# A change to a kernel

A Trainium2 kernel in raw Bass. Each change is traced through the code before it is run; then its result is given, and at the end why.

## The inputs

From the reference program:

~~~python
kernel_name = 'mk_sandwich_d1_jaxref_r8_84cd4a'
~~~

The reference program's inputs, by name, type and shape:

~~~text
L0_attn_x: float32 [8, 512, 128]
L0_attn_norm_g: float32 [128]
L0_attn_norm_b: float32 [128]
L0_attn_Wq: float32 [128, 1024]
L0_attn_Wkv: float32 [128, 2048]
L0_attn_q_scale: float32 [64]
L0_attn_k_scale: float32 [64]
L0_attn_null_kv: float32 [16, 4, 64]
L0_attn_Wout: float32 [1024, 128]
L0_ffn_weight: float32 [128, 128]
L0_ffn_bias: float32 [128]
~~~

## The kernel

This version passes the check below. Parts that the changes do not touch are left out, as marked.

~~~python
from contextlib import ExitStack
import concourse.bass as bass
from concourse import mybir
F32 = mybir.dt.float32
F32R = mybir.dt.float32r
ALU = mybir.AluOpType
ACT = mybir.ActivationFunctionType
AX = mybir.AxisListType
B, N, DIM = 8, 512, 128
# ... lines 10 to 19 stand in the diff
KEYS = N + NNULL
BOUND = 64.0
DIST = 384 + N + NNULL
EPS = 1e-5
Q0 = [max(0, 128 * kt - NNULL) for kt in range(KT)]
# ... lines 25 to 46 stand in the diff
def group_of(u):
    return ("q", u + 2) if u % 2 == 0 else ("k", u + 3)
# ... lines 49 to 68 left out
TURN = 2
class Body:
    def __init__(self, b, first=False, last=False):
        self.b, self.first, self.last = b, first, last
        self.uses = bank_uses(first, last)
# ... lines 74 to 83 left out
        before = self.before[bank]
        return self.start[bank] - (len(before) - before.index((key[0], key[1] + self.shift)))
    def w(self, *key):
        bank = next(i for i, uses in enumerate(self.uses) if key in uses)
        return self._at(bank, key), bank
# ... lines 89 to 92 left out
    def n(self, *key):
        return self._at(TURN, key)
# ... lines 95 to 102 left out
    def pair(self, v):
        return self.b * PAIRS + v
class Prologue(Body):
    def __init__(self):
        self.b, self.first, self.last = -1, False, False
        self.uses, self.start = USES_PRO, [0] * 3
    def late(self, u):
        return len(USES_PRO[1])
class Tail(Body):
    def __init__(self):
        last = Body(B - 1, last=True)
        self.b, self.first, self.last = B - 1, False, True
        self.uses, self.before, self.shift = USES_TAIL, last.uses, 0
        self.start = [s + len(u) for s, u in zip(last.start, last.uses)]
def every_batch(eng, prologue, body, tail):
    prologue(Prologue())
    body(Body(0, first=True))
    with eng.Fori(1, B - 1) as b:
        body(Body(b))
    body(Body(B - 1, last=True))
    tail(Tail())
def wait_apart(eng, sem, value, carrier):
# ... lines 125 to 132 stand in the diff
    maxima = nc.dram_tensor("maxima", (B * PAIRS, 2, N), F32, kind="Internal").ap()
    v_ends = nc.dram_tensor("v_ends", (B, NNULL, H * DH), F32, kind="Internal").ap()
    with ExitStack() as ctx:
        def sb(name, shape, dt=F32):
            return ctx.enter_context(nc.sbuf_tensor(name, shape, dt))
# ... lines 138 to 141 left out
        def sem(name):
            return ctx.enter_context(nc.semaphore(name))
        ident = sb("ident", [128, 128])
        ones2 = sb("ones2", [128, 128])
        ones_sb = sb("ones", [128, 128])
        eps_sb = sb("eps", [128, 1])
        ones = ones_sb[:, 0:DH]
# ... lines 149 to 160 left out
        var, lnv, rstd = sb("var", [128, TT]), sb("lnv", [128, TT]), sb("rstd", [128, TT])
        fstats, fmv = sb("fstats", [128, TT, 6]), sb("fmv", [128, TT, 2])
        flnv, frstd = sb("flnv", [128, TT]), sb("frstd", [128, TT])
        xln, xn = sb("xln", [128, TT, DIM]), sb("xn", [128, TT, DIM])
# ... lines 165 to 170 stand in the diff
        endsT = split("endsT", [128, ENDS])
        xnT = split("xnT", [128, N])
        k_hi, k_lo = split("k", [128, PAIRS, KEYS])
        q_hi, q_lo = [[sb(f"q_{part}{s}", [128, N], F32R) for s in range(2)] for part in ("hi", "lo")]
# ... lines 175 to 180 stand in the diff
        qn, kn = [sb(name, [128, TT, 256]) for name in ("qn", "kn")]
        probs_sb = [sb(f"probs{s}", [128, 2, PW]) for s in range(2)]
        probs = [[t[:, h, :] for h in range(2)] for t in probs_sb]
        added = [[sb(f"added{s}{h}", [128, QN[1]]) for h in range(2)] for s in range(2)]
        heads = sb("heads", [128, PAIRS, N])
# ... lines 186 to 193 left out
        wd_sb, xd, xdT, xnT_f, out_sb = g_y[:, 0:128], g_y[:], flat(u_sb), flat(tmp), g_s
        ps_scores = psum("ps_scores", [128, 4, 512])
        ps_heads = psum("ps_heads", [128, 512])
        ps_work = psum("ps_work", [128, 3, 512])
        ident_in, consts_in, late_in = sem("ident_in"), sem("consts_in"), sem("late_in")
        weights_in = [sem(f"weights_in{i}") for i in range(3)]
        rows_in, rows_late, wout_in = sem("rows_in"), sem("rows_late"), sem("wout_in")
        x_loaded, x1_loaded, out_stored = sem("x_loaded"), sem("x1_loaded"), sem("out_stored")
        cleared = sem("cleared")
        w_high, w_low, w_v_low, gb_in = sem("w_high"), sem("w_low"), sem("w_v_low"), sem("gb_in")
        work_filled = [sem(f"work_filled{i}") for i in range(3)]
        work_evacuated = [sem(f"work_evacuated{i}") for i in range(3)]
# ... lines 206 to 212 left out
        scored, exped = sem("scored"), sem("exped")
        masked_early, masked = sem("masked_early"), sem("masked")
        adding, summed = sem("adding"), sem("summed")
        weighted, headed = sem("weighted"), sem("headed")
        y_summed = sem("y_summed")
# ... lines 218 to 225 left out
        wd_ready, null_ready = sem("wd_ready"), sem("null_ready")
        qk_scaled = sem("qk_scaled")
# ... lines 228 to 235 stand in the diff
        s_var, s_rstd, s_turn, s_turned = sem("s_var"), sem("s_rstd"), sem("s_turn"), sem("s_turned")
        s_features, s_projected = sem("s_features"), sem("s_projected")
# ... lines 238 to 259 left out
        N_CONST, N_LATE, N_ROWS = 5, 3, 4
        HALF = [slice(0, DH), slice(DH, 128)]
        BIAS = [slice(0, PAD + 1), slice(DH, DH + PAD + 1)]
        block = ctx.enter_context(nc.Block())
        @block.sync
        def _(sp):
# ... lines 266 to 290 left out
            def search():
                nulls = null_kv.rearrange("h c (d a) -> h c d a", a=1)
                sp.dma_start(s_dist, c_dist).then_inc(s_dist_in, 16)
                def one_pair(b, u, i):
# ... lines 295 to 304 left out
                    for half in range(2):
                        sp.dma_start(maxima[bass.ds(i, 1), half].rearrange("a (t p) -> p (a t)", p=128),
                                     s_neg[:, TT * half:TT * half + TT], allow_slow_non_contiguous=True).then_inc(s_stored, 16)
# ... lines 308 to 311 left out
                sp.dma_start(one(out_t, b), out_sb[:].rearrange("p (t d) -> p t d", d=DIM)).then_inc(out_stored, 16)
            def store_ends(c, k):
# ... lines 314 to 327 stand in the diff
                load_x1(0)
            def body(c):
# ... lines 330 to 343 stand in the diff
            def tail(c):
                for k in range(2):
                    sp.wait_ge(out_ready, B + k)
                    sp.dma_start(out_t[B - 1, :, 2 * k:2 * k + 2, :],
                                 out_sb[:, 256 * k:256 * k + 256].rearrange("p (t d) -> p t d", d=DIM)).then_inc(out_stored, 16)
                sp.wait_ge(out_stored, 16 * (B + 1))
            every_batch(sp, prologue, body, tail)
        @block.gpsimd
        def _(pool):
            pool.memset(eps_sb[:], EPS).then_inc(eps_set, 1)
            null4 = null_kv.rearrange("(u a) (n c) d -> c a n d u", a=2, c=2)
            for half in range(2):
                for n in range(NNULL):
                    pool.dma_start(null_k[HALF[half], :, n], null4[0, half, n], allow_slow_non_contiguous=True) \
                        .then_inc(null_in, 16)
            pool.memset(null_v[:], 0.0).then_inc(cleared, 1)
# ... lines 360 to 366 stand in the diff
                for half in range(2):
                    pool.dma_start(q_rows[s][BIAS[half], :], c_qrows).then_inc(loaded, 16)
                    pool.dma_start(k_rows[BIAS[half], pairs.start * KEYS:pairs.stop * KEYS],
                                   c_krows[half, :, pairs].rearrange("r u n -> r (u n)")).then_inc(loaded, 16)
            def mask(c, u, j):
                for half in range(2):
                    p = probs[u % 2][half]
                    wait_apart(pool, exped, c.b * (PAIRS * 2 * NC) + (u * NC + j) * 2 + half + 1, pool_waited)
                    if j == 0:
                        pool.affine_select(out=p[:, 0:Q0[1]], in_=p[:, 0:Q0[1]], compare_op=ALU.is_ge, fill=0.0,
                                           base=NNULL, pattern=[[1, Q0[1]]], channel_multiplier=-1)
                    for kt in CHUNKS[j]:
                        if kt > 0:
                            width = min(128, QN[kt])
                            tk = p[:, PCOL[kt]:PCOL[kt] + width]
                            last = pool.affine_select(out=tk, in_=tk, compare_op=ALU.is_ge, fill=0.0,
                                                      base=0, pattern=[[1, width]], channel_multiplier=-1)
                    if j == 1:
# ... lines 385 to 390 stand in the diff
                for half in range(2):
                    p, a = probs[u % 2][half], added[u % 2][half]
                    pool.wait_ge(masked_early, c.pair(u) * 2 + half + 1)
                    pool.tensor_tensor(a[:], p[:, Q0[1]:N], p[:, PCOL[1]:PCOL[1] + QN[1]], ALU.add).then_inc(adding, 1)
            def add_rest(c, u):
                for half in range(2):
                    p, a = probs[u % 2][half], added[u % 2][half]
# ... lines 398 to 404 stand in the diff
                pool.wait_ge(s_stored, S_ROUNDS * 32)
                pool.wait_ge(rows_in, 16 * N_ROWS)
                pool.wait_ge(rows_late, 16 * N_ROWS)
            large_flag = if_large(pool, search)
            def set_rows(c, v):
                if not isinstance(c, Prologue):
                    wait_apart(pool, scored, (c.pair(v) - 1) * 2 * NC, pool_waited)
                with pool.If(large_flag > 0):
                    for half in range(2):
                        row = DH * half + MAX_ROW
                        pool.dma_start(q_rows[v % 2][row:row + 1, :], maxima[bass.ds(c.pair(v), 1), half]).then_inc(max_in, 16)
                    wait_apart(pool, max_in, c.pair(v) * 32 + 32, pool_waited)
# ... lines 417 to 421 left out
            def body(c):
                for u in STEPS:
# ... lines 424 to 429 stand in the diff
                    mask(c, u, 1)
                    add_first(c, u)
# ... lines 432 to 437 stand in the diff
            act.preload_act_table_set("natural_log_exp_and_others")
            def search():
                def one_pair(b, u, i):
                    for k in range(2):
# ... lines 442 to 444 left out
                        act.activation(rstd[:], lnv[:], ACT.Exp, scale=-0.5).then_inc(s_rstd, 1)
# ... lines 446 to 448 left out
                    act.activation(s_kr[:, 0:NNULL], ps_work[:, 0, 0:NNULL], ACT.Ln).then_inc(s_ln, 1)
                    act.wait_ge(s_ln, i * 3 + 3)
                    act.activation(s_qr, s_qr, ACT.Exp, scale=-0.5)
                    act.activation(s_kr, s_kr, ACT.Exp, scale=-0.5).then_inc(s_roots, 1)
                each_pair(act, one_pair)
            if_large(act, search)
            def exps(c, u, j):
                p0, v = PCOL[CHUNKS[j][0]], u % PAIRS
                k = (u * NC + j) * 2
# ... lines 458 to 463 stand in the diff
                if isinstance(c, Prologue) and u > 5:
                    act.wait_ge(early_filled, u - 5)
                    act.wait_ge(reduced, u - 5)
                    src = ps_scores[:, 2 * (u - 6):2 * (u - 6) + 2, :]
# ... lines 468 to 471 left out
            def roots(c, u):
# ... lines 473 to 475 left out
                act.activation(r_tok[:], ln_ss[:], ACT.Exp, scale=-0.5).then_inc(rooted, 1)
            def root_sum(c, v):
                n = c.n("sum", v)
                act.wait_ge(work_filled[TURN], n + 1)
                act.activation(r_s[:], ps_work[:, TURN, :], ACT.Ln).then_inc(work_evacuated[TURN], 1)
                act.wait_ge(work_evacuated[TURN], n + 1)
                act.activation(r_s[:], r_s[:], ACT.Exp, scale=-1.0).then_inc(root_ready, 1)
            def high_q(c, v):
                n, bank = c.w("qT", v)
# ... lines 485 to 490 stand in the diff
                act.wait_ge(work_filled[bank], n + 1)
                act.activation(k_hi[:, v % PAIRS, NNULL:NNULL + N], ps_work[:, bank, :], ACT.Copy).then_inc(k_high, 1)
            def rstd_of(ready, k, v, ln, ln_done, dst, done):
                act.wait_ge(ready, (k + 1) * TT)
                act.activation(ln[:], v[:, :, 1], ACT.Ln, bias=eps_sb[:, 0:1]).then_inc(ln_done, 1)
                act.wait_ge(ln_done, k + 1)
                act.activation(dst[:], ln[:], ACT.Exp, scale=-0.5).then_inc(done, 1)
            def high_x(c, k):
# ... lines 499 to 502 left out
                else:
                    act.activation(xnT_f, ps_work[:, bank, :], ACT.Identity, bias=b_sb[:, 0:1], scale=g_sb[:, 0:1]) \
                        .then_inc(work_evacuated[bank], 1)
                    act.wait_ge(work_evacuated[bank], n + 1)
                    act.activation(xnT[0][:], xnT_f, ACT.Copy).then_inc(x_high[1], 1)
            def evacuate_work(c, uses):
                for what, t in uses:
                    if what == "xT":
                        high_x(c, t)
                    if on_scalar(what, t):
                        n, bank = c.w(what, t)
# ... lines 514 to 521 stand in the diff
            def split_weights(k, parts):
                act.wait_ge(weights_in[k], 16)
                act.activation(parts[0][:], w_in[:, k, :], ACT.Copy).then_inc(w_high, 1)
# ... lines 525 to 598 left out
        def _(pe):
            def search():
                def one_pair(b, u, i):
                    pe.wait_ge(s_turn, i + 1)
                    for k, src in enumerate((xln, xn)):
                        for t in range(TT):
                            mm = pe.transpose(ps_work[:, k, 128 * t:128 * t + 128], src[:, t, :], ident[:])
# ... lines 606 to 628 left out
            def use_work(c, *key):
                n, bank = c.w(*key)
                if not (isinstance(n, int) and n < 1):
                    pe.wait_ge(work_evacuated[bank], n)
                return ps_work[:, bank, :]
            def filled(c, *key):
                return work_filled[c.w(*key)[1]]
# ... lines 636 to 639 left out
            def project(c, u):
                what, v = group_of(u)
                weights, src, lead = (w_q, xnT, 0) if what == "q" else (w_k, xlnT, NNULL)
                cols = slice(128 * (v % PAIRS), 128 * (v % PAIRS) + 256)
# ... lines 644 to 649 left out
                dst = ps_scores[:, 2 * (u - 6):2 * (u - 6) + 2, :] if early else ps_work[:, 0:2, :]
                for t in range(TT):
                    at = lead + 128 * t
                    o = dst[:, t // 2, 256 * (t % 2):256 * (t % 2) + 256]
                    mm = product(o, [x_[:, at:at + 128] for x_ in src], [w[:, cols] for w in weights])
                mm.then_inc(early_filled if early else work_filled[0], 1)
            def turn(c, what, v):
                src, col = (qn if what == "qT" else kn), 128 * (v % 2)
                scaled = step_of(what[0], v)
                if c.first and scaled < 0 or isinstance(c, Prologue) and scaled > 5:
                    pe.wait_ge(early_scaled, scaled % PAIRS - 5)
                else:
                    pe.wait_ge(work_evacuated[0], c.tok(scaled) + 1)
# ... lines 663 to 668 stand in the diff
                    pe.wait_ge(work_evacuated[TURN], c.n("qT", u) + 1)
                    if c.first and u == 1:
                        pe.wait_ge(rows_late, 16 * N_ROWS)
                    pe.wait_ge(rows_set, c.pair(u) + 1)
# ... lines 673 to 675 left out
                for kt in CHUNKS[j]:
                    at_keys = u * KEYS + 128 * kt
                    end = min(128 * kt + 128, KEYS)
                    tiles = [k_hi[:, u, 128 * kt:end], k_lo[:, u, 128 * kt:end],
                             k_hi[:, u, 128 * kt:end], k_rows[:, at_keys:at_keys + end - 128 * kt]]
                    parts = list(zip(tiles, (q_hi, q_hi, q_lo, q_rows), (HALF, HALF, HALF, BIAS)))
                    for n, (kk, qq, rows) in enumerate(parts):
                        for half in range(2):
# ... lines 684 to 699 stand in the diff
                    for half in range(2):
                        h0 = DH * (2 * (u % PAIRS) + half)
                        mm = pe.matmul(ps_heads[HALF[half], Q0[kt]:], v_sb[:, kt, h0:h0 + DH],
# ... lines 703 to 708 stand in the diff
                for half in range(2):
                    pe.matmul(o[HALF[half], 0:Q0[1]], ones, probs[u % 2][half][:, 0:Q0[1]], start=True, stop=True)
                for half in range(2):
                    mm = pe.matmul(o[HALF[half], Q0[1]:], ones, added[u % 2][half][:], start=True, stop=True)
                mm.then_inc(work_filled[TURN], 1)
            def end_values(c, k):
                o = use_work(c, "e", k)
                pe.wait_ge(ends_low, 1)
# ... lines 717 to 723 left out
            def transposes(o, src, done):
                for t in range(TT):
                    mm = pe.transpose(o[:, 128 * t:128 * t + 128], src(t), ident[:])
# ... lines 727 to 733 left out
            def add_out(o, t, pairs, shared=False):
                for v in pairs:
                    mm = pe.matmul(o, heads[:, v, 128 * t:128 * t + 128], wout_sb[:, v, :],
                                   start=(v == 0 and not (shared and t % 2)),
                                   stop=(v == PAIRS - 1 and not (shared and t % 2 == 0)))
# ... lines 739 to 744 stand in the diff
                mm.then_inc(filled(c, "y", k), 1)
            def turn_xd(c, b):
                pe.wait_ge(xd_ready, b + 1)
                transposes(use_work(c, "xd", 0), lambda t: xd[:, 128 * t:128 * t + 128], filled(c, "xd", 0))
            def linear(c):
                o = use_work(c, "f", 0)
                n, bank = c.w("xd", 0)
                pe.wait_ge(work_evacuated[bank], n + 1)
                for t in range(TT):
                    mm = pe.matmul(o[:, 128 * t:128 * t + 128], xdT[:, 128 * t:128 * t + 128], wdT[:],
                                   start=True, stop=True)
                mm.then_inc(filled(c, "f", 0), 1)
            def prologue(c):
# ... lines 758 to 773 left out
                pe.wait_ge(rows_in, 16 * N_ROWS)
            def fill(c, uses):
                for what, t in uses:
                    if what in ("u0", "v0", "v1"):
# ... lines 778 to 789 stand in the diff
                    if what == "wd":
                        pe.wait_ge(wd_ready, 1)
                        pe.transpose(use_work(c, "wd", 0)[:, 0:128], wd_sb, ident[:]).then_inc(work_filled[0], 1)
# ... lines 793 to 796 left out
            def body(c):
                for u in STEPS:
# ... lines 799 to 823 left out
                    if c.ahead(group_of(u)[1]):
                        pe.wait_ge(work_evacuated[0], c.tok(u) + 1)
# ... lines 826 to 829 left out
                if c.first:
                    pe.wait_ge(wout_in, 16)
            def tail(c):
# ... lines 833 to 845 stand in the diff
                    for i in range(2):
                        pe.matmul(f[k][:, 128 * i:128 * i + 128], ones_sb[0:1, :], bias_sb[0:1, :],
                                  start=(i == 0), stop=False)
                pe.wait_ge(step, DVE_STEPS_PRO + DVE_STEPS_FIRST + (B - 2) * DVE_STEPS_LOOP + DVE_STEPS_SCALED)
                for i in range(12):
                    pe.matmul(ps_scores[:, 2, 0:128], ident[:], bias_sb[:], start=True, stop=True)
                for k in range(2):
                    pe.wait_ge(xd_ready, B + k)
                    for i in range(2):
                        at = 256 * k + 128 * i
                        mm = pe.transpose(ps_scores[:, k, 128 * i:128 * i + 128], xd[:, at:at + 128], ident[:])
                    mm.then_inc(xd_turned, 1)
                for k in range(2):
                    pe.wait_ge(xd_copied, k + 1)
                    for i in range(2):
                        at = 256 * k + 128 * i
                        mm = pe.matmul(f[k][:, 128 * i:128 * i + 128], xdT[:, at:at + 128], wdT[:], start=False, stop=(i == 1))
# ... lines 863 to 865 left out
        def _(dve):
            own = Steps(dve, step, dve_waited)
            stepped, settle = own.stepped, own.settle
            def fetch(c, *key):
                n, bank = c.w(*key)
                dve.wait_ge(work_filled[bank], n + 1)
                return ps_work[:, bank, :]
# ... lines 873 to 936 left out
            def evacuated(c, *key):
                return work_evacuated[c.w(*key)[1]]
# ... lines 939 to 979 left out
                    dve.tensor_tensor(xlnT[1][:, mid], src, xlnT[0][:, mid], ALU.subtract).then_inc(evacuated(c, "xT", k), 1)
# ... lines 981 to 983 left out
            def evacuate_v(c, what, t):
                half = int(what[1])
                cols = slice(512 * half, 512 * half + 512)
# ... lines 987 to 995 left out
            def normalise(c, u):
# ... lines 997 to 1008 left out
                dst = qn if what == "q" else kn
# ... lines 1010 to 1013 left out
            def split_k(c, v):
# ... lines 1015 to 1017 left out
                dve.wait_ge(k_high, c.pair(v) + 1)
                dve.tensor_tensor(k_lo[:, u, mid], src, k_hi[:, u, mid], ALU.subtract).then_inc(evacuated(c, "kT", v), 1)
            def split_q(c, v):
                s = v % 2
                src = fetch(c, "qT", v)
                dve.wait_ge(q_high, c.pair(v) + 1)
                dve.scalar_tensor_tensor(q_lo[s][:], src, qk_scale[:, 0:1], q_hi[s][:],
                                         ALU.mult, ALU.subtract).then_inc(evacuated(c, "qT", v), 1)
# ... lines 1026 to 1032 stand in the diff
                settle()
                stepped(dve.tensor_scalar(scl[:, 0:nb], amax[:, 0:nb], 1 / 7.5, 1e-30, ALU.mult, ALU.max))
                settle()
# ... lines 1036 to 1108 left out
            def evacuate(c, uses):
                for what, t in uses:
# ... lines 1111 to 1114 left out
                    if what == "xd":
                        dve.tensor_copy(xdT, fetch(c, "xd", 0)).then_inc(evacuated(c, "xd", 0), 1)
                    if what == "wd":
                        dve.tensor_copy(wdT[:], fetch(c, "wd", 0)[:, 0:128]).then_inc(evacuated(c, "wd", 0), 1)
                    if what == "f":
# ... lines 1120 to 1125 stand in the diff
            def prologue(c):
                own.start(0)
# ... lines 1128 to 1130 left out
                dve.wait_ge(cleared, 2)
# ... lines 1132 to 1164 left out
            def body(c):
                own.start(DVE_STEPS_PRO if c.first else (c.b - 1) * DVE_STEPS_LOOP + (DVE_STEPS_PRO + DVE_STEPS_FIRST))
                for u in STEPS:
                    width = 128 if c.first else N
                    if c.first and u == 2:
                        dve.wait_ge(w_v_low, 1)
                    if c.behind(u - 2):
# ... lines 1172 to 1177 stand in the diff
                        reduce_squares(c, u)
                    if c.ahead(u + 2):
# ... lines 1180 to 1203 left out
                    evacuate(c, c.place(LATE, u))
                    evacuate(c, c.closing(u))
                    if u == 4:
                        quantise_round(width)
                    if not c.last and u == 1:
                        prep_xn(c.b + 1)
                if not c.first:
                    finish_out(c.b - 1)
                if c.first:
                    own.check(DVE_STEPS_FIRST)
                elif not c.last:
                    own.check(DVE_STEPS_LOOP)
            def scale_halves(k, dst, src):
                for t in (2, 3):
                    dve.tensor_scalar(dst[:, t, :], src(t), fmv[:, t, 0:1], None, ALU.subtract).then_inc(tiles_centred, 1)
                dve.wait_ge(frstd_ready, (B - 1) * 3 + k + 1)
                for t in (0, 1):
                    stepped(dve.tensor_scalar(dst[:, t, :], src(t), fmv[:, t, 0:1], frstd[:, t:t + 1],
                                              ALU.subtract, ALU.mult))
# ... lines 1223 to 1228 stand in the diff
                layer_stats(y, fstats, fmv, fvar_ready, y_summed)
                dve.wait_ge(fvar_ready, ((B - 1) * 3 + 1) * TT)
# ... lines 1231 to 1233 left out
                dve.wait_ge(fvar_ready, ((B - 1) * 3 + 2) * TT)
# ... lines 1235 to 1254 left out
                for k in range(2):
                    cols = slice(256 * k, 256 * k + 256)
# ... lines 1257 to 1261 left out
class Steps:
    def __init__(self, eng, sem, carrier):
        self.carrier = carrier
        self.eng, self.sem, self.base, self.k = eng, sem, 0, 0
    def start(self, base):
        self.base, self.k = base, 0
    def stepped(self, ins):
        self.k += 1
        ins.then_inc(self.sem, 1)
    def settle(self, apart=False):
        if apart:
            wait_apart(self.eng, self.sem, self.base + self.k, self.carrier)
        else:
            self.eng.wait_ge(self.sem, self.base + self.k)
# ... lines 1276 to 1279 left out
def _constants():
# ... lines 1281 to 1286 left out
    parts = [high, slopes - high]
    keys = np.arange(N + NNULL)
    query = np.arange(N)[None, :] + NNULL
# ... lines 1290 to 1303 stand in the diff
    key_high = (by_key.view(np.uint32) + 2048 & 0xFFFFF000).astype(np.uint32).view(np.float32)
    for n, part in enumerate((key_high, by_key - key_high)):
        for half in range(2):
# ... lines 1307 to 1333 left out
~~~

## The check

Each version is built for the chip and then run in the instruction-level simulator with its race detector on. The run must end, and the outputs must be finite and agree with the reference within bounds. A version can fail by a data race, a semaphore race, a deadlock, NaN or inf, wrong values, a read of memory that it has not written, or a refusal by the build. The simulator fills memory that was never written with NaN and refuses most reads of bytes that still belong to an earlier tile.

## Change 1, to the kernel above

~~~diff
--- before.py
+++ after.py
@@ -10,10 +10,10 @@
 H, DH, NNULL = 16, 64, 2
 PAIRS = H // 2
 TT = N // 128
-KT = (N + NNULL + 127) // 128
-KCOLS = KT * 128
+KT = N // 128
 GROUP = 16
-KEY_ROW = 2 * KT + (KT - 1) * (128 // GROUP - 1)
+SPANS = KT + 1
+KEY_ROW = 2 * SPANS + (SPANS - 1) * (128 // GROUP - 1)
 PAD = KEY_ROW + 2
 MAX_ROW = PAD
 SCALE = 8.0
@@ -25,22 +25,24 @@
 QN = [N - q for q in Q0]
 PCOL = [sum(QN[:kt]) for kt in range(KT)]
 PW = sum(QN)
-CHUNKS = [(0,), (1,), (2, 3, 4)]
+CHUNKS = [(0,), (1,), (2, 3)]
 NC = len(CHUNKS)
 CW = [sum(QN[kt] for kt in c) for c in CHUNKS]
 STEPS = range(PAIRS)
-MIDDLE = {0: [("v0", 2)], 1: [("y", 0)], 2: [("v1", 0)], 3: [("v1", 2)], 4: [("xT", 0)], 6: [("xd", 0)],
-          7: [("v0", 0)]}
+MIDDLE = {0: [("ce", 0)], 1: [("y", 0)], 2: [("v1", 0)], 3: [("v1", 2)], 4: [("xT", 0)], 5: [("v0", 0)],
+          6: [("xd", 0)], 7: [("v0", 2)]}
 END_FIRST = {0: [("e", 0), ("u0", 0), ("u0", 1)], 3: [("e", 1)]}
-LATE = {0: [("v0", 3)], 1: [("y", 1)], 2: [("v1", 1)], 3: [("v1", 3)], 4: [("xT", 1)], 6: [("f", 0)], 7: [("v0", 1)]}
+LATE = {1: [("y", 1)], 2: [("v1", 1)], 3: [("v1", 3)], 4: [("xT", 1)], 5: [("v0", 1)], 6: [("f", 0)], 7: [("v0", 3)]}
 def on_scalar(what, t):
     return what == "e" or what in ("u0", "v0", "v1") and t > 0
 def slot(table, u, first, last):
     uses = table.get(u, [])
     if first:
-        uses = [("wd", 0) if k[0] == "xd" else k for k in uses if k[0] not in ("y", "f")]
+        uses = [("wd", 0) if k[0] == "xd" else k for k in uses if k[0] not in ("y", "f", "ce")]
+        if u == 0 and table in (MIDDLE, LATE):
+            uses = uses + [("u0", 2 if table is MIDDLE else 3)]
     if last:
-        uses = [k for k in uses if k[0] != "xT" and not (k[0] == "v0" and u == 7)]
+        uses = [k for k in uses if k[0] not in ("xT", "v0")]
         if u == 7 and table in (MIDDLE, LATE):
             uses = uses + [("yl", 0 if table is MIDDLE else 1)]
     return uses
@@ -125,8 +127,8 @@
     eng.wait_ge(sem, value)
     if not isinstance(value, int):
         eng.sem_inc(carrier, 1)
-DVE_STEPS_PRO, DVE_STEPS_FIRST, DVE_STEPS_LOOP = 12, 19, 35
-DVE_STEPS_SCALED = 44
+DVE_STEPS_PRO, DVE_STEPS_FIRST, DVE_STEPS_LOOP = 12, 19, 40
+DVE_STEPS_SCALED = 55
 def layer(nc, ins, out):
     (x, norm_g, norm_b, wq, wkv, q_scale, k_scale, null_kv, wout, weight, bias,
      c_ident, c_ones2, c_krows, c_qrows, c_dist, c_slopes) = ins
@@ -165,6 +167,7 @@
         xlnT = split("xlnT", [128, KEYS])
         ENDS = B * NNULL
         AT_ENDS = slice(128, 128 + ENDS)
+        AT_END = 400
         x_ends = sb("x_ends", [ENDS, DIM])
         end_stats, end_mv = sb("end_stats", [ENDS, 6]), sb("end_mv", [ENDS, 2])
         end_ln, end_rstd = (sb(n, [ENDS, 1]) for n in ("end_ln", "end_rstd"))
@@ -175,6 +178,11 @@
         k_rows = sb("k_rows", [128, PAIRS * KEYS], F32R)
         q_rows = [sb(f"q_rows{s}", [128, N], F32R) for s in range(2)]
         v_sb = sb("v_sb", [128, KT, H * DH])
+        v_out = sb("v_out", [ENDS, H * DH])
+        qe_hi, qe_lo, qe_rows, ke_hi, ke_lo = (sb(n, [128, PAIRS, NNULL], F32R)
+                                               for n in ("qe_hi", "qe_lo", "qe_rows", "ke_hi", "ke_lo"))
+        v_end, p_end = sb("v_end", [ENDS, 2 * DH]), sb("p_end", [ENDS, 2, PAIRS, NNULL])
+        r_end, end_ws = sb("r_end", [128, PAIRS, NNULL]), sb("end_ws", [128, 2, PAIRS, NNULL])
         r_s = sb("r_s", [128, N])
         sq = sb("sq", [128, 2, N])
         ss, ln_ss, r_tok = sb("ss", [128, 4 * TT]), sb("ln_ss", [128, 4 * TT]), sb("r_tok", [128, 4 * TT])
@@ -228,8 +236,10 @@
         ends_in, ends_var, ends_logged, ends_rooted = sem("ends_in"), sem("ends_var"), sem("ends_logged"), sem("ends_rooted")
         ends_stats = sem("ends_stats")
         ends_normed, ends_turned, ends_high, ends_low = sem("ends_normed"), sem("ends_turned"), sem("ends_high"), sem("ends_low")
-        v_ends_cleared, v_ends_out = sem("v_ends_cleared"), [sem(f"v_ends_out{k}") for k in range(2)]
-        v_ends_in = [sem(f"v_ends_in{k}") for k in range(2)]
+        v_ends_out = [sem(f"v_ends_out{k}") for k in range(2)]
+        v_ends_in = sem("v_ends_in")
+        ends_copied, ends_exped, ends_masked = sem("ends_copied"), sem("ends_exped"), sem("ends_masked")
+        ends_weighted, ends_fixed, ends_kept = sem("ends_weighted"), sem("ends_fixed"), sem("ends_kept")
         pool_waited, dve_waited = sem("pool_waited"), sem("dve_waited")
         scales_in, found, large_found = sem("scales_in"), sem("found"), sem("large_found")
         s_dist_in, s_loaded, s_step = sem("s_dist_in"), sem("s_loaded"), sem("s_step")
@@ -314,14 +324,16 @@
                 n, bank = c.w("e", k)
                 sp.wait_ge(work_evacuated[bank], n + 1)
                 cols = slice(512 * k, 512 * k + 512)
-                sp.dma_start(v_ends.rearrange("b n d -> (b n) d")[:, cols], v_sb[0:ENDS, KT - 1, cols]) \
+                sp.dma_start(v_ends.rearrange("b n d -> (b n) d")[:, cols], v_out[:, cols]) \
                     .then_inc(v_ends_out[k], 16)
-            def load_ends(c, b, k):
-                sp.wait_ge(weighted, c.pair(0) + 4 if k == 0 else c.pair(0))
-                sp.wait_ge(v_ends_out[k], 16)
-                cols = slice(512 * k, 512 * k + 512)
-                sp.dma_start(v_sb[0:NNULL, KT - 1, cols], v_ends[bass.ds(b, 1), :, cols].rearrange("b n d -> (b n) d")) \
-                    .then_inc(v_ends_in[k], 16)
+            def load_ends(c):
+                for k in range(2):
+                    sp.wait_ge(v_ends_out[k], 16)
+                if not c.first:
+                    sp.wait_ge(ends_fixed, c.b)
+                for n in range(NNULL):
+                    sp.dma_start(v_end[n:ENDS:NNULL, :], v_ends[bass.ds(c.b, 1), n].rearrange("b (u d) -> (b u) d", d=2 * DH)) \
+                        .then_inc(v_ends_in, 16)
             def load_x1(b):
                 sp.dma_start(x1[:], one(x_t, b)).then_inc(x1_loaded, 16)
             def prologue(c):
@@ -330,14 +342,12 @@
                 if not c.last:
                     sp.wait_ge(normed, c.b * 2 + 1)
                     sp.dma_start(x_in[:], one(x_t, c.b + 1)).then_inc(x_loaded, 16)
+                if c.first:
+                    store_ends(c, 0)
+                    store_ends(c, 1)
+                    load_ends(c)
                 if not c.first:
-                    load_ends(c, c.b, 1)
-                if not c.last:
-                    if c.first:
-                        store_ends(c, 0)
-                        store_ends(c, 1)
-                    load_ends(c, c.b + 1, 0)
-                if not c.first:
+                    load_ends(c)
                     sp.wait_ge(out_ready, c.b)
                     store(c.b - 1)
                     load_x1(c.b)
@@ -360,7 +370,6 @@
             for t in [t[:] for t in xlnT]:
                 pool.memset(t[:, 0:NNULL].bitcast(F32), 0.0)
             pool.memset(ones_sb[:], 1.0).then_inc(cleared, 1)
-            pool.memset(v_sb[:, KT - 1, :], 0.0).then_inc(v_ends_cleared, 1)
             pool.wait_ge(weights_in[1], 16)
             for s, loaded in enumerate((rows_in, rows_late)):
                 pairs = slice(0, 2) if s == 0 else slice(2, PAIRS)
@@ -385,6 +394,22 @@
                         last.then_inc(masked_early, 1)
                     if j == NC - 1:
                         last.then_inc(masked, 1)
+            def copy_ends(c, u):
+                wait_apart(pool, work_evacuated[TURN], c.n("qT", u) + 1, pool_waited)
+                if c.first and u < 2:
+                    pool.wait_ge((rows_in, rows_late)[u], 16 * N_ROWS)
+                for dst, src in ((qe_hi, q_hi[u % 2][:, N - NNULL:]), (qe_lo, q_lo[u % 2][:, N - NNULL:]),
+                                 (qe_rows, q_rows[u % 2][:, N - NNULL:]), (ke_hi, k_hi[:, u, N:]), (ke_lo, k_lo[:, u, N:])):
+                    last = pool.tensor_copy(dst[:, u, :], src)
+                last.then_inc(ends_copied, 1)
+            def mask_ends(c, b):
+                wait_apart(pool, ends_exped, b + 1, pool_waited)
+                p = p_end[:].rearrange("p h u q -> p h (u q)")
+                pool.affine_select(out=p, in_=p, compare_op=ALU.is_ge, fill=0.0, base=0,
+                                   pattern=[[0, 2], [-2, PAIRS], [0, NNULL]], channel_multiplier=1).then_inc(ends_masked, 1)
+                wait_apart(pool, ends_masked, b * 2 + 1, pool_waited)
+                pool.affine_select(out=p, in_=p, compare_op=ALU.is_ge, fill=0.0, base=0,
+                                   pattern=[[0, 2], [2, PAIRS], [1, NNULL]], channel_multiplier=-1).then_inc(ends_masked, 1)
             def add_first(c, u):
                 if c.behind(u - 2):
                     pool.wait_ge(work_filled[TURN], c.n("sum", u - 2) + 1)
@@ -398,7 +423,7 @@
                     pool.wait_ge(masked, c.pair(u) * 2 + half + 1)
                     for kt in range(2, KT):
                         at = Q0[kt] - Q0[1]
-                        pool.wait_ge(adding, c.pair(u) * 6 + half * 2 + kt)
+                        pool.wait_ge(adding, c.pair(u) * 4 + half + kt)
                         pool.tensor_tensor(a[:, at:], a[:, at:], p[:, PCOL[kt]:PCOL[kt] + QN[kt]], ALU.add) \
                             .then_inc(adding if kt < KT - 1 else summed, 1)
             def search():
@@ -424,6 +449,9 @@
                     if c.behind(u - 1):
                         mask(c, u - 1, 2)
                         add_rest(c, u - 1)
+                    if u == 0 and not c.first:
+                        mask_ends(c, c.b - 1)
+                    copy_ends(c, u)
                     mask(c, u, 0)
                     if c.ahead(u + 1):
                         set_rows(c, u + 1)
@@ -432,6 +460,7 @@
             def tail(c):
                 mask(c, PAIRS - 1, 2)
                 add_rest(c, PAIRS - 1)
+                mask_ends(c, B - 1)
             every_batch(pool, prologue, body, tail)
         @block.scalar
         def _(act):
@@ -458,6 +487,9 @@
                 act.wait_ge(scored, c.b * (PAIRS * 2 * NC) + k + 2)
                 if j == 0 and c.behind(u - 2):
                     act.wait_ge(work_filled[TURN], c.n("sum", u - 2) + 1)
+                if v == PAIRS - 1 and j == NC - 1:
+                    act.activation(p_end[:].rearrange("p h u q -> p h (u q)"),
+                                   ps_scores[0:ENDS, k % 4:k % 4 + 2, AT_END:AT_END + ENDS], ACT.Exp).then_inc(ends_exped, 1)
                 act.activation(probs_sb[v % 2][:, :, p0:p0 + CW[j]], ps_scores[:, k % 4:k % 4 + 2, 0:CW[j]], ACT.Exp) \
                     .then_inc(exped, 2)
             def squares(c, u):
@@ -485,6 +517,8 @@
                 act.wait_ge(work_filled[bank], n + 1)
                 if not isinstance(c, Prologue):
                     act.wait_ge(scored, (c.pair(v) - 1) * 2 * NC)
+                    if not (c.first and v < 2):
+                        act.wait_ge(ends_copied, c.pair(v) - 1)
                 act.activation(q_hi[v % 2][:], ps_work[:, bank, :], ACT.Copy, scale=qk_scale[:, 0:1]).then_inc(q_high, 1)
             def high_k(c, v):
                 n, bank = c.w("kT", v)
@@ -514,8 +548,7 @@
                         cols = slice(512, 1024) if what == "v1" else slice(0, 512)
                         act.wait_ge(work_filled[bank], n + 1)
                         if what == "e":
-                            act.wait_ge(v_ends_cleared, 1)
-                            act.activation(v_sb[0:ENDS, KT - 1, 512 * t:512 * t + 512], ps_work[0:ENDS, bank, :], ACT.Copy) \
+                            act.activation(v_out[:, 512 * t:512 * t + 512], ps_work[0:ENDS, bank, :], ACT.Copy) \
                                 .then_inc(work_evacuated[bank], 1)
                             continue
                         act.activation(v_sb[:, t, cols], ps_work[:, bank, :], ACT.Copy).then_inc(work_evacuated[bank], 1)
@@ -663,6 +696,7 @@
                 transposes(use_work(c, what, v), lambda t: src[:, t, col:col + 128], filled(c, what, v))
             def scores(c, u, j):
                 k = (u * NC + j) * 2
+                with_ends = u == PAIRS - 1 and j == NC - 1
                 if not (c.first and k < 4):
                     pe.wait_ge(exped, c.b * (PAIRS * 2 * NC) + k - 2)
                 if j == 0:
@@ -684,16 +718,24 @@
                             o = ps_scores[0:end - 128 * kt, (k + half) % 4, at:at + QN[kt]]
                             mm = pe.matmul(o, kk[rows[half], :], qq[u % 2][rows[half], Q0[kt]:],
                                            start=(n == 0), stop=(n == len(parts) - 1))
-                            if kt == CHUNKS[j][-1] and n == len(parts) - 1:
+                            if kt == CHUNKS[j][-1] and n == len(parts) - 1 and not with_ends:
                                 mm.then_inc(scored, 1)
                     at += QN[kt]
+                if with_ends:
+                    pe.wait_ge(ends_copied, c.pair(PAIRS - 1) + 1)
+                    kr_ends = k_rows[:].rearrange("p (u n) -> p u n", n=KEYS)[:, :, N:]
+                    parts = list(zip((ke_hi[:], ke_lo[:], ke_hi[:], kr_ends), (qe_hi, qe_hi, qe_lo, qe_rows),
+                                     (HALF, HALF, HALF, BIAS)))
+                    for n, (kk, qq, rows) in enumerate(parts):
+                        for half in range(2):
+                            mm = pe.matmul(ps_scores[0:ENDS, (k + half) % 4, AT_END:AT_END + ENDS],
+                                           kk[rows[half]], qq[rows[half], :, :].rearrange("p u q -> p (u q)"),
+                                           start=(n == 0), stop=(n == len(parts) - 1))
+                            if n == len(parts) - 1:
+                                mm.then_inc(scored, 1)
             def weigh(c, u):
                 k = c.pair(u)
                 pe.wait_ge(masked, 2 * k + 2)
-                if c.first and u == 0:
-                    pe.wait_ge(ends_low, 1)
-                if u % 4 == 0 and not c.first:
-                    pe.wait_ge(v_ends_in[u // 4], c.b * 16)
                 if c.behind(u - 1):
                     pe.wait_ge(headed, k)
                 for kt in range(KT):
@@ -703,6 +745,14 @@
                                        probs[u % 2][half][:, PCOL[kt]:PCOL[kt] + QN[kt]],
                                        start=(kt == 0), stop=(kt == KT - 1))
                 mm.then_inc(weighted, 1)
+            def weigh_ends(c, b, o):
+                pe.wait_ge(ends_masked, b * 2 + 2)
+                pe.wait_ge(v_ends_in, b * 32 + 32)
+                for half in range(2):
+                    p = p_end[:, half].rearrange("p u q -> p (u q)")
+                    pe.matmul(o[HALF[half], 0:ENDS], v_end[:, DH * half:DH * half + DH], p, start=True, stop=True)
+                    mm = pe.matmul(o[HALF[half], ENDS:2 * ENDS], ones[0:ENDS, :], p, start=True, stop=True)
+                return mm
             def sums(c, u):
                 o = use_work(c, "sum", u)
                 pe.wait_ge(summed, c.pair(u) * 2 + 2)
@@ -739,6 +789,8 @@
                 return mm
             def project_out(c, k):
                 pe.wait_ge(headed, c.pair(0))
+                if k == 1:
+                    pe.wait_ge(ends_fixed, c.b)
                 o = use_work(c, "y", k)
                 for i in range(2):
                     mm = add_out(o[:, 128 * i:128 * i + 128], 2 * k + i, range(PAIRS))
@@ -778,12 +830,14 @@
                         value_tile(c, what, t)
                     if what == "e":
                         end_values(c, t)
+                    if what == "ce":
+                        weigh_ends(c, c.b - 1, use_work(c, "ce", 0)).then_inc(filled(c, "ce", 0), 1)
                     if what == "y":
                         project_out(c, t)
                     if what == "yl":
                         o = use_work(c, "yl", t)
                         pe.wait_ge(headed, c.pair(PAIRS - 2))
-                        for i in range(2):
+                        for i in range(2 if t == 0 else 1):
                             add_out(o[:, 128 * i:128 * i + 128], 2 * t + i, range(PAIRS - 2), True)
                     if what == "xd":
                         turn_xd(c, c.b - 1)
@@ -833,13 +887,15 @@
                 pe.wait_ge(headed, c.pair(PAIRS - 1))
                 sums(c, PAIRS - 1)
                 weigh(c, PAIRS - 1)
+                weigh_ends(c, B - 1, ps_scores[:, 0, :]).then_inc(ends_weighted, 1)
                 for v in (PAIRS - 2, PAIRS - 1):
                     pe.wait_ge(headed, c.pair(v) + 1)
-                    for k in range(2):
-                        for i in range(2):
-                            mm = add_out(ps_work[:, k, 128 * i:128 * i + 128], 2 * k + i, [v], True)
-                        if v == PAIRS - 1:
+                    for t in range(TT - 1):
+                        mm = add_out(ps_work[:, t // 2, 128 * (t % 2):128 * (t % 2) + 128], t, [v], True)
+                        if v == PAIRS - 1 and t == 1:
                             mm.then_inc(y_summed, 1)
+                pe.wait_ge(ends_fixed, B)
+                add_out(ps_work[:, 1, 128:256], TT - 1, range(PAIRS), True).then_inc(y_summed, 1)
                 pe.wait_ge(exped, B * PAIRS * 2 * NC)
                 f = (ps_heads, ps_scores[:, 3, :])
                 for k in range(2):
@@ -1026,7 +1082,23 @@
             def finish_heads(c, u):
                 dve.wait_ge(root_ready, c.pair(u) + 1)
                 dve.wait_ge(weighted, c.pair(u) + 1)
+                dve.tensor_copy(r_end[:, u % PAIRS, :], r_s[:, N - NNULL:]).then_inc(ends_kept, 1)
                 dve.tensor_tensor(heads[:, u % PAIRS, :], ps_heads[:, :], r_s[:], ALU.mult).then_inc(headed, 1)
+            def keep_ends(src, done):
+                dve.tensor_copy(end_ws[:].rearrange("p a u q -> p (a u q)"), src[:, 0:2 * ENDS]).then_inc(done, 1)
+            def fix_ends(c, b):
+                w, t, last = end_ws[:, 0], end_ws[:, 1], heads[:, :, N - NNULL:]
+                dve.wait_ge(ends_kept, b * PAIRS + PAIRS)
+                stepped(dve.tensor_tensor(t, t, r_end[:], ALU.mult))
+                stepped(dve.tensor_tensor(w, w, r_end[:], ALU.mult))
+                settle()
+                stepped(dve.tensor_scalar(t, t, 1.0, None, ALU.add))
+                dve.wait_ge(headed, b * PAIRS + PAIRS)
+                stepped(dve.tensor_tensor(w, w, last, ALU.add))
+                settle()
+                stepped(dve.reciprocal(t, t))
+                settle()
+                dve.tensor_tensor(last, w, t, ALU.mult).then_inc(ends_fixed, 1)
             def quantise_scale(src, width):
                 nb = width // 32
                 stepped(dve.tensor_reduce(amax[:, 0:nb], blocks(src), AX.X, ALU.max, apply_absolute_value=True))
@@ -1120,6 +1192,8 @@
                         finish_f(c)
                     if what == "xT":
                         evacuate_x(c, t)
+                    if what == "ce":
+                        keep_ends(fetch(c, "ce", 0), evacuated(c, "ce", 0))
             def low_weights(k, parts):
                 dve.wait_ge(w_high, k + 1)
                 dve.tensor_tensor(parts[1][:], w_in[:, k, :], parts[0][:], ALU.subtract).then_inc(w_low, 1)
@@ -1172,6 +1246,10 @@
                         finish_heads(c, u - 2)
                     if c.ahead(u + 1):
                         split_q(c, u + 1)
+                    if u == 1 and not c.first:
+                        n, bank = c.w("ce", 0)
+                        dve.wait_ge(work_evacuated[bank], n + 1)
+                        fix_ends(c, c.b - 1)
                     if u == 6:
                         dequantise(width, wd_ready if c.first else xd_ready)
                     if c.ahead(group_of(u)[1]):
@@ -1223,6 +1301,10 @@
             def tail(c):
                 finish_heads(c, PAIRS - 2)
                 finish_heads(c, PAIRS - 1)
+                dve.wait_ge(ends_weighted, 1)
+                stepped(dve.tensor_copy(end_ws[:].rearrange("p a u q -> p (a u q)"), ps_scores[:, 0, 0:2 * ENDS]))
+                settle()
+                fix_ends(c, B - 1)
                 def tiles_of(banks):
                     return lambda t: banks[t // 2][:, 128 * (t % 2):128 * (t % 2) + 128]
                 y = tiles_of((ps_work[:, 0, :], ps_work[:, 1, :]))
@@ -1290,14 +1372,14 @@
     krows = np.zeros((2, PAD + 1, PAIRS, N + NNULL), np.float32)
     qrows = np.zeros((PAD + 1, N), np.float32)
     krows[:, MAX_ROW, :, :] = 1.0
-    for kt in range(KT):
+    for kt in range(SPANS):
         for n, part in enumerate(parts):
             for half in range(2):
-                krows[half, n * KT + kt, :, :] = part[half::2][:, None] * (keys // 128 == kt)
-            qrows[n * KT + kt] = -(query - 128.0 * kt - 64)
-    for kt in range(KT - 1):
+                krows[half, n * SPANS + kt, :, :] = part[half::2][:, None] * (keys // 128 == kt)
+            qrows[n * SPANS + kt] = -(query - 128.0 * kt - 64)
+    for kt in range(SPANS - 1):
         for r in range(1, 128 // GROUP):
-            row = 2 * KT + kt * (128 // GROUP - 1) + r - 1
+            row = 2 * SPANS + kt * (128 // GROUP - 1) + r - 1
             krows[:, row, :, :] = (keys // 128 == kt) & (keys % 128 >= GROUP * r)
             qrows[row] = np.where(query < 128 * kt + GROUP * r, -64.0, 0.0)
     by_key = ((keys % 128 - 64) * slopes[:, None].astype(np.float64)).astype(np.float32)
~~~

### Trace

1. The hunks in order.
 - Constants: KT 5→4, SPANS=5, CHUNKS (0),(1),(2,3). MIDDLE and LATE move the v0 tiles and add "ce".
 - Step totals: LOOP 35→40, SCALED 44→55.
 - Tiles: AT_END=400, v_out, qe_hi/lo/rows, ke_hi/lo, v_end, p_end, r_end, end_ws.
 - Semaphores: one v_ends_in, plus ends_copied, exped, masked, weighted, fixed and kept.
 - SP: store from v_out, load into v_end.
 - Pool: v_sb memset gone; copy_ends, mask_ends and a new adding count.
 - ACT: extra exp into p_end, q write waits ends_copied, "e" goes to v_out.
 - PE: end scores, weigh_ends, ends_fixed waits, tail order.
 - DVE: r_end copy, keep_ends, fix_ends.
 - Constants rows use SPANS.

2. Sizes. Q0=[0,126,254,382] and QN=[512,386,258,130], so chunk 2 has 388 columns. Columns 400..415 lie past it and inside the 512-column bank. The largest new tile is v_out, 4 KiB per partition; v_sb gives back 4 KiB. Growth is small.

3. End scores. Does sharing a bank spoil accumulation? Groups kt=2 and kt=3 have finished before the first `start` at 400, and the two halves use different banks. The Trainium skill's PSUM page says a starting matmul clears bits, not data, so the finished columns stay. For u=7, j=2, k=46: banks 2 and 3. `scored` is suppressed in the kt loop and raised once per half at the end, again 2. Closed by the `not with_ends` condition.

4. Mask. The first select keeps p-2u>=0, the second keeps -p+2u+q>=0. With p=2u+n, only n<=q of the same pair stays. Key 512+n is visible to query 510+q exactly then. The pattern counts 2*8*2=32 match the 2*16 elements. Arithmetic correct.

5. Adding counts. The first add gives one per half; kt=2 gives one more per half, kt=3 goes to `summed`. That is 4 per pair. Half 0: kt=2 waits +2 (both add_first), kt=3 waits +3. Half 1: kt=2 waits +3, kt=3 waits +4. Consistent.

6. DVE steps. fix_ends has five `stepped` calls: t*r, w*r, t+1, w+last, reciprocal. 35+5=40. The tail adds one copy and five: 44+5+6=55. The algebra is (heads + W*r)/(1+S*r), the renormalisation wanted. `settle()` stands between dependent steps.

7. v_end. `v_end[n:ENDS:NNULL, :]` takes pair u at partition 2u+n, in step with p_end. Two DMAs of 16 give 32 per batch; PE waits b*32+32. The reload for batch b waits `ends_fixed >= b`, which follows weigh_ends(b-1) through evacuation. No partial count can serve as both.

8. Can Pool overwrite qe for batch b+1 pair 0 while PE still reads it for batch b? Pool first runs mask(c,-1,2), which waits for exped of pair 7 chunk 2, and that follows `scored` of the end matmuls. Closed. For q_hi, ACT waits `ends_copied >= pair(v)-1`, covering pair v-2, the last reader of that slot. q_lo is written only after q_high. k_hi of a pair is rewritten several q groups later, behind those same ACT waits.

9. Does the k tile exist when copy_ends reads it? group_of(1) is ("k",4) and group_of(2) is ("q",4), so k precedes q, and the wait on qT's evacuation covers it. high_k writes columns 2..513, so `k_hi[:, u, N:]` is written.

10. Who writes each partition that copy_ends reads? `dst[:, u, :]` and `q_rows[u % 2][:, N - NNULL:]` both take all 128 partitions. q_hi, q_lo, k_hi and k_lo are written by full-height instructions. q_rows is written by `pool.dma_start(q_rows[s][BIAS[half], :], c_qrows)` with BIAS = 0..PAD and 64..64+PAD.
 KEY_ROW = 2*5 + 4*7 = 38, PAD = 40. The rows written are 0..40 and 64..104. The MAX_ROW DMA writes rows 40 and 104, already inside.
 Rows 41..63 and 105..127 are named by no printed write.

11. Is there a clear that closes this? The printed Pool memsets are eps_sb, null_v, the xlnT null columns and ones_sb; `cleared` reaches 2 through null_v and ones_sb. None names q_rows. PE uses q_rows only through `qq[...][rows[half], ...]` with BIAS, so the earlier kernel had no use for those rows. Parts of the DVE prologue and sync are left out; a clear there is not shown and no printed wait of copy_ends refers to one: it waits only qT's evacuation and rows_in or rows_late. The rows waits cover the BIAS DMAs alone.

12. First trip: c.first, u=0. Pool waits rows_in=64, copies q_hi and q_lo, then reads q_rows[0][41..63, 510:512] as part of a 128-partition tensor_copy. Those bytes hold the simulator's never-written fill. The result lands in qe_rows rows 41..63, which PE never reads (BIAS again), so the numbers would stay right; the read itself is the offence. It repeats for q_rows[1] at u=1.

13. Remaining places. In the tail, weigh_ends writes ps_scores bank 0, last exponentiated in pair 7 chunk 1, before ends_exped; DVE copies it out and PE's transposes wait for the step total. project_out k=1 waits ends_fixed=b, met by DVE at u=1 after ce at u=0, with no cycle visible. v0 tiles of the next batch at step 5 overwrite pairs 0..3 after their weighing; the exact PE order is in left-out lines.

14. Weighing. Counts, bank use and algebra hold. The one fault met on every schedule is the full-height copy from q_rows, at the first trip of copy_ends, before any output. It should be reported as a read of never-written memory; the fill being NaN, a non-finite report for the same instruction is the near alternative. A pass is left only if a left-out line clears q_rows or the simulator tolerates copied fill.

Verdict before the run: it reads memory that it has not written, or goes out of bounds (chance of passing: 27 in 100).

### Result

The version was refused by the build.

~~~text
AssertionError: matmul: the stationary operand (lhsT) lowers to [[4112, 41], [514, 8], [1, 2]], which must be a [K, M] pattern with exactly one free dimension (got 3 dims including the partition dim); slice or rearrange lhsT so its free dims merge (the compiler back end: "RHS AP can only have one free dimension")
  line 920, in _: every_batch(pe, prologue, body, tail)
  line 121, in every_batch: body(Body(0, first=True))
  line 883, in body: scores(c, u, 2)
  line 731, in scores: mm = pe.matmul(ps_scores[0:ENDS, (k + half) % 4, AT_END:AT_END + ENDS],
~~~

## Trying a fix

The message refuses a stationary operand lowered to [[4112, 41], [514, 8], [1, 2]]. That is `kr_ends` in `scores(c, u, 2)`: `k_rows` has rows of PAIRS * KEYS = 8 * 514 = 4112, BIAS takes 41 partitions, and `[:, :, N:]` takes 2 of each 514 columns. The 512-column gaps keep 8 and 2 from merging. The trace did not name this. `ke_hi` and `ke_lo` are dense, so their 16 columns merge. A repair must supply those bias columns densely; `copy_ends` already gathers the other operands and its rows waits cover both loads. The new copy takes only the BIAS partitions, because no printed line writes the rest; the `q_rows` copy of steps 10 to 12 has that exposure and gets the same bounds.

~~~diff
--- before.py
+++ after.py
@@ -180,6 +180,6 @@
         v_sb = sb("v_sb", [128, KT, H * DH])
         v_out = sb("v_out", [ENDS, H * DH])
-        qe_hi, qe_lo, qe_rows, ke_hi, ke_lo = (sb(n, [128, PAIRS, NNULL], F32R)
-                                               for n in ("qe_hi", "qe_lo", "qe_rows", "ke_hi", "ke_lo"))
+        qe_hi, qe_lo, qe_rows, ke_hi, ke_lo, ke_rows = (sb(n, [128, PAIRS, NNULL], F32R)
+                                                        for n in ("qe_hi", "qe_lo", "qe_rows", "ke_hi", "ke_lo", "ke_rows"))
         v_end, p_end = sb("v_end", [ENDS, 2 * DH]), sb("p_end", [ENDS, 2, PAIRS, NNULL])
         r_end, end_ws = sb("r_end", [128, PAIRS, NNULL]), sb("end_ws", [128, 2, PAIRS, NNULL])
@@ -399,6 +399,9 @@
                 if c.first and u < 2:
                     pool.wait_ge((rows_in, rows_late)[u], 16 * N_ROWS)
+                for rows in BIAS:
+                    pool.tensor_copy(qe_rows[rows, u, :], q_rows[u % 2][rows, N - NNULL:])
+                    pool.tensor_copy(ke_rows[rows, u, :], k_rows[rows, u * KEYS + N:u * KEYS + KEYS])
                 for dst, src in ((qe_hi, q_hi[u % 2][:, N - NNULL:]), (qe_lo, q_lo[u % 2][:, N - NNULL:]),
-                                 (qe_rows, q_rows[u % 2][:, N - NNULL:]), (ke_hi, k_hi[:, u, N:]), (ke_lo, k_lo[:, u, N:])):
+                                 (ke_hi, k_hi[:, u, N:]), (ke_lo, k_lo[:, u, N:])):
                     last = pool.tensor_copy(dst[:, u, :], src)
                 last.then_inc(ends_copied, 1)
@@ -724,6 +727,5 @@
                 if with_ends:
                     pe.wait_ge(ends_copied, c.pair(PAIRS - 1) + 1)
-                    kr_ends = k_rows[:].rearrange("p (u n) -> p u n", n=KEYS)[:, :, N:]
-                    parts = list(zip((ke_hi[:], ke_lo[:], ke_hi[:], kr_ends), (qe_hi, qe_hi, qe_lo, qe_rows),
+                    parts = list(zip((ke_hi[:], ke_lo[:], ke_hi[:], ke_rows[:]), (qe_hi, qe_hi, qe_lo, qe_rows),
                                      (HALF, HALF, HALF, BIAS)))
                     for n, (kk, qq, rows) in enumerate(parts):
~~~

`ke_rows` has rows of 16 adjacent elements, so its free dims merge as those of `ke_hi` do. The narrow copies come before the full-height ones, and `ends_copied` still rises once per pair, on the last copy over all 128 partitions. The tile adds 64 bytes per partition. Reuse across batches is covered as for `qe_rows`. The larger risk is a second fault: the build stopped before the vector engine was traced, and no race has yet been tested. Chance of passing: 62 in 100.

The patched version failed with a data race.

~~~text
RaceCondition: Serialization hazard (Pool instruction with Q7 core 4 reading SBUF partitions 64-79 then Pool instruction with Q7 core 0 reading SBUF partitions 64-79): the earlier instruction is Pool instruction #23 and engine Pool is only synchronized with Pool instructions through #13 when the current instruction issues; two Q7 cores both reading, or both writing, the same 16 SBUF partitions at the same time can corrupt data and hang the Pool engine (seen on trn2 hardware). Make the Pool engine wait for the earlier instruction's completion before it issues the current one.
Earlier instruction:
I-257 :  PL TensorTensor wait:S[w_high]>=3 out=[dt.float32r@w_v_lo_set:[[1024, 128], [1, 1024]]] in=[dt.float32@heads_set+2048:[[4096, 128], [1, 1024]], dt.float32r@w_v_hi_set:[[1024, 128], [1, 1024]]] op=AluOpType.subtract  update:S[w_v_low]++1
Current instruction:
[cut]
~~~

### A second try, on top of the first

The run shows the refusal gone and a new fault brought by the first patch. The message puts core 4 of an earlier full-height Pool TensorTensor on partitions 64-79 and core 0 of a later Pool instruction on the same 16, with Pool synchronised only through #13, short of #23. The current instruction is cut, but BIAS[1] starts at 64 and the row copies in `copy_ends` are the new ones starting there; cores count from that start, so core 0 gets 64-79. A repair needs every row copy full height, so each core keeps its partitions, and data in rows 41..63 and 105..127, the exposure of steps 10 to 12. Clearing just the copied columns before the row DMAs supplies it; a wait for `cleared` at 2 orders those DMAs after the clears.

~~~diff
--- before.py
+++ after.py
@@ -370,5 +370,10 @@
             for t in [t[:] for t in xlnT]:
                 pool.memset(t[:, 0:NNULL].bitcast(F32), 0.0)
+            for s in range(2):
+                pool.memset(q_rows[s][:, N - NNULL:].bitcast(F32), 0.0)
+            for u in range(PAIRS):
+                pool.memset(k_rows[:, u * KEYS + N:u * KEYS + KEYS].bitcast(F32), 0.0)
             pool.memset(ones_sb[:], 1.0).then_inc(cleared, 1)
+            pool.wait_ge(cleared, 2)
             pool.wait_ge(weights_in[1], 16)
             for s, loaded in enumerate((rows_in, rows_late)):
@@ -399,8 +404,7 @@
                 if c.first and u < 2:
                     pool.wait_ge((rows_in, rows_late)[u], 16 * N_ROWS)
-                for rows in BIAS:
-                    pool.tensor_copy(qe_rows[rows, u, :], q_rows[u % 2][rows, N - NNULL:])
-                    pool.tensor_copy(ke_rows[rows, u, :], k_rows[rows, u * KEYS + N:u * KEYS + KEYS])
                 for dst, src in ((qe_hi, q_hi[u % 2][:, N - NNULL:]), (qe_lo, q_lo[u % 2][:, N - NNULL:]),
+                                 (qe_rows, q_rows[u % 2][:, N - NNULL:]),
+                                 (ke_rows, k_rows[:, u * KEYS + N:u * KEYS + KEYS]),
                                  (ke_hi, k_hi[:, u, N:]), (ke_lo, k_lo[:, u, N:])):
                     last = pool.tensor_copy(dst[:, u, :], src)
~~~

Every row copy again starts at partition 0, so no core meets another's partitions there. The ten clears take the bitcast form already used for `xlnT` and precede the second `cleared` increment, so the wait covers them before the row DMAs. Two increments are printed, so a count of 2 is reachable. The build now evidently passes; what remains is an ordering or value fault later in the run that the race hid, or setup storage shared in left-out lines. Chance of passing: 66 in 100.

The patched version passed the check.

The pass confirms that the dense `ke_rows` with full-height copies ends the refusal and the core conflict; it was not run on a chip. The patch cures both. "A repair needs every row copy full height" is too strong: the message itself offers a wait for the earlier instruction. "A repair must supply those bias columns densely" is too strong as well: the message asks only for one free dimension, not for adjacent columns. No run had the full-height copies without the clears, so the need for the clears is unproven. The row DMAs now also wait for `null_v` and `ones_sb`.

## Why change 1 failed

The rule, one free dimension for lhsT, comes from the message. Before the change, the ordinary scores met it: they take `k_rows[:, at_keys:at_keys + end - 128 * kt]`, one contiguous run inside a single pair.

The second fault came with the first patch. In a Pool compute instruction the Q7 cores are counted from the start partition of the operand, and two cores both reading, or both writing, the same 16 partitions at once are a hazard on trn2.

On a chip. The build refuses this version, so no program exists and nothing reaches a chip.

The trace in hindsight. Step 3 went wrong. It checked bank, columns and the `scored` count of the end matmuls, but never formed the pattern of `kr_ends`, and so took the stationary operand as legal unexamined. The printed rearrange and slice give strides 514 and 1 at once; setting them beside the dense `ke_hi` shows that this operand differs.

Steps 10 to 12 raised a read of `q_rows` rows 41..63 and 105..127. The printed lines name no writer, but no run tested that read: the first try copied only the `BIAS` rows, and the patched version clears the copied columns first. Step 14 called it met on every schedule although the build comes first.

The numbers of steps 5, 6 and 10 stand: 4 `adding` counts per pair, 40 and 55 steps, PAD 40.

To carry over. When a change gives a matmul a new stationary operand, write out its [step, count] list and check that the free dimensions merge into one, before tracing any semaphore or data.
